# A change to a kernel

A Trainium2 kernel in raw Bass. Each change is traced through the code before it is run; then its result is given, and at the end why.

## The inputs

From the reference program:

~~~python
kernel_name = 'mk_gnn_preln_d4_gnn_r16_2e2a41'
~~~

The reference program's inputs, by name, type and shape:

~~~text
x: float32 [625, 768]
src: int32 [10000]
dst: int32 [10000]
edge_type_3: int32 [10000]
node_type_3: int32 [625]
L0_gnn_W1: float32 [768, 2048]
L0_gnn_a1_src: float32 [4, 512]
L0_gnn_a1_dst: float32 [4, 512]
L0_gnn_b1: float32 [2048]
L0_gnn_W2: float32 [2048, 768]
L0_gnn_a2_src: float32 [1, 768]
L0_gnn_a2_dst: float32 [1, 768]
L0_gnn_b2: float32 [768]
L1_gnn_W1: float32 [768, 2048]
L1_gnn_att_src1: float32 [4, 512]
L1_gnn_att_dst1: float32 [4, 512]
L1_gnn_b1: float32 [2048]
L1_gnn_W2: float32 [2048, 768]
L1_gnn_att_src2: float32 [1, 768]
L1_gnn_att_dst2: float32 [1, 768]
L1_gnn_b2: float32 [768]
L2_gnn_node_emb: float32 [3, 128]
L2_gnn_w_rel1: float32 [3, 896, 896]
L2_gnn_w_root1: float32 [896, 896]
L2_gnn_b1: float32 [896]
L2_gnn_w_rel2: float32 [3, 896, 768]
L2_gnn_w_root2: float32 [896, 768]
L2_gnn_b2: float32 [768]
L2_gnn_w_rel3: float32 [3, 768, 768]
L2_gnn_w_root3: float32 [768, 768]
L2_gnn_b3: float32 [768]
L3_gnn_W1: float32 [768, 768]
L3_gnn_a_src1: float32 [8, 96]
L3_gnn_a_dst1: float32 [8, 96]
L3_gnn_b1: float32 [768]
L3_gnn_W2: float32 [768, 768]
L3_gnn_a_src2: float32 [1, 768]
L3_gnn_a_dst2: float32 [1, 768]
L3_gnn_b2: float32 [768]
~~~

## The kernel

This version passes the check below. Parts that the changes do not touch are left out, as marked.

~~~python
import numpy as np
import concourse.bass as bass
from concourse import mybir
from contextlib import ExitStack
F32, F32R, F16, BF16 = mybir.dt.float32, mybir.dt.float32r, mybir.dt.float16, mybir.dt.bfloat16
U16, I32 = mybir.dt.uint16, mybir.dt.int32
ALU, ACT, AX = mybir.AluOpType, mybir.ActivationFunctionType, mybir.AxisListType
N, D, E, R, TD = 625, 768, 10000, 3, 128
NT = 5
P = N // NT
NP = 628
HC = NP // 2
ET = E // P
EG = 1
NG = ET // EG
SLOTS = 7
MOST = -(-ET // SLOTS)
ETP = SLOTS * MOST
LOADED = 5
BACK = 3
KW = 125
NW = R * N // KW
NB = 18
SP2 = N + 1
DOTS = 2 * NT
BANK = 512
BANKS = 8
STAGED, SPLIT = 3 * 384, 5 * 384
LOADS = 4
WMAX = 384
SLOPE, EPS, ABSENT, FLOOR = 0.2, 1e-5, -1e37, -1e30
PASSES = ((0, 0), (0, 1), (1, 0))
EARLY_K = 4
FIRST_MATRIX = {1: ("project", 1, 0, 256), 2: ("relation", 1, 0, 0, 384), 3: ("project", 3, 0, 384)}
EXACT = 4096.0
CLONES = 2
GAT_HEADS = {0: (4, 512), 1: (4, 512), 3: (8, 96)}
RGCN_IN = {1: 7, 2: 7, 3: 6}
RGCN_CHUNKS = {1: ((0, 384), (384, 256), (640, 256)), 2: ((0, 384), (384, 384)), 3: ((0, 384), (384, 384))}
AGAIN_AFTER = {(0, 1): (0, 1), (0, 2): (2, 3), (1, 0): (4,)}
SCRATCH = 512
class Signals:
    def __init__(self, sems, known):
        self.sems, self.known, self.counts, self.seen = sems, known, dict.fromkeys(sems, 0), {}
    def up(self, name, *key, by=1):
        self.counts[name] += by
        self.seen[key] = (name, self.counts[name])
        return self.sems[name], by
    def same(self, key, *other):
        self.seen[other] = self.seen[key]
    def at(self, *key):
        name, value = self.known.get(key, (next(iter(self.sems)), 1))
        return self.sems[name], value
def groups(w):
    return ((0, 4, 256), (4, 1, 256)) if w <= 256 else ((0, 2, BANK), (2, 2, BANK), (4, 1, BANK))
def tick(l, h, t, lag=3):
    if t == 0:
        yield ("mask_rows", l, h, 0)
    if 0 <= t < NT:
        yield ("score_rows", l, h, t)
    if t + 1 < NT:
        yield ("mask_rows", l, h, t + 1)
    if 1 <= t <= NT:
        yield ("softmax", l, h, t - 1)
    if lag <= t < NT + lag:
        yield ("attention_T", l, h, t - lag)
def normalized(l, d):
    yield ("norm_T", l, d)
    yield ("norm_in", l, d)
def rows_of(s):
    yield ("rows", s)
    yield ("rows_lo", s)
    yield ("dots", s, 0, DOTS)
def wide_heads(l):
    heads = 4
    def chunk(h, i):
        return ("project", l, 2 * h + i, 256)
    def scored(h, d):
        yield ("mask_rows", l, h, d)
        yield ("score_rows", l, h, d)
        if d:
            yield ("softmax", l, h, d - 1)
    if l == 0:
        tiles = [(i, k) for i in range(2) for k in range(6)]
        def k_tile():
            i, k = tiles.pop(0)
            yield ("part", chunk(0, i), k, k + 1)
            yield ("split", chunk(0, i), k + 1)
            if k == 5:
                yield ("rows", chunk(0, i))
# ... lines 91 to 204 left out
def gat_steps(l):
# ... lines 206 to 231 left out
            if t >= 3:
                yield ("attention_T", l, (t - 3) // NT, (t - 3) % NT)
            if d == 2 and h + 1 < heads:
                yield ("spread", l, h + 1)
            if h and d == 4:
                yield ("aggregate", l, h - 1, 0)
            if h > 1 and d == 0:
                yield ("aggregate_rest", l, h - 2, 0)
            if h > 1 and d == 1:
                yield ("elu", l, h - 2, 0)
        h = heads - 1
        yield from (("aggregate", l, h, 0), ("aggregate_rest", l, h, 0), ("elu", l, h, 0), ("elu_sum", l, h, 0), ("elu_high", l, h, 0))
    else:
        yield from wide_heads(l)
    h = heads
    for c in range(3):
        yield ("project2", l, c, 256)
        yield from rows_of(("project2", l, c, 256))
    yield from (("score_sum", l, h), ("spread", l, h), ("scores", l, h))
    for t in range(NT + 2):
        yield from tick(l, h, t, 2)
        if l == 1 and t == 1:
            yield ("split_to", FIRST_MATRIX[2], STAGED // WMAX)
        if t >= 4:
            yield ("output", l, t - 4)
            if t > 4 and l != 3:
                yield from normalized(l + 1, t - 5)
    if l == 3:
        yield ("output", l, 3)
        yield ("output", l, 4)
        return
    if l == 1:
        yield ("pick_rows",)
    yield ("output", l, 3)
# ... lines 266 to 340 left out
    def begin(s, tiles):
        if s in FIRST_MATRIX.values():
            out["early", s] = tiles[:EARLY_K]
    for l, (heads, dh) in GAT_HEADS.items():
        w1, w2 = I[f"W1_{l}"], I[f"W2_{l}"]
        rows = 128 if l < 3 else 96
# ... lines 347 to 375 left out
def build(nc, I, out, known):
    ctx = ExitStack()
    with ctx:
        STEPS = list(steps())
        tiles_of, _ = weight_tiles(I)
        first_tile, W, begun, wend = {}, [], {}, {}
# ... lines 382 to 390 left out
        def ring(columns):
            wide = next(first_tile[s] for s in STEPS if s[0] == "relation")
            at_col, before = [], []
            for n in range(len(W)):
                size = 256 if n < wide else WMAX
                i = (n if n < wide else n - wide) % (columns // size)
                at_col.append(i * size)
                over = [m for m in range(max(0, n - 16), n)
                        if at_col[m] < i * size + size and i * size < at_col[m] + (256 if m < wide else WMAX)]
                before.append(over[-1] if over else None)
            return at_col, before
        stage_col, stage_before = ring(STAGED)
        pair_col, pair_before = ring(SPLIT)
        def staged(n):
            _, rows, w = W[n]
            return stage[:rows, stage_col[n]:stage_col[n] + w]
        def pair(n, part, w=None):
            _, rows, width = W[n]
            return pairs[:rows, part, pair_col[n]:pair_col[n] + (w or width)]
# ... lines 410 to 441 left out
        sems = {n: ctx.enter_context(nc.semaphore(n)) for n in names + dmas}
        G = Signals(sems, known)
        up, at = G.up, G.at
        base = -(-nc.sbuf_base // 32) * 32
        def sb(name, shape, dt, off):
            off = -(-off // 32) * 32
            return nc.alloc_sbuf_tensor_at(name, shape, dt, offset=base + off)
        tile_b = 2 * NP * 4
        XB = sb("XB", [128, 7, 2, NP], F32R, 0)
        o1 = 7 * tile_b
        XA = sb("XA", [128, 9, 2, NP], F32R, o1)
        og = o1 + 9 * tile_b
        def sg(name, shape, dt, size):
            nonlocal og
            t = sb(name, shape, dt, og)
            og += -(-size // 32) * 32
            return t
        Hg = sg("Hg", [P, NT, 2, 1024], F32R, NT * 2 * 1024 * 4)
        AT = sg("AT", [P, NT, 2, NP], F32R, NT * 2 * NP * 4)
# ... lines 461 to 469 left out
        asp = sg("asp", [P, 2, 8, NT], F32, 2 * 8 * NT * 4)
        asq = sg("asq", [P, 2, NT], F32, 2 * NT * 4)
# ... lines 472 to 481 left out
        MT = sb("MT", [128, R, NT, NP], F32R, ol); ol += R * NT * NP * 4
# ... lines 483 to 486 left out
        def sl(name, shape, dt, size):
            nonlocal ol
            t = sb(name, shape, dt, ol)
            ol += -(-size // 32) * 32
            return t
# ... lines 492 to 498 left out
        def sc(name, shape, dt, size):
            nonlocal oc
            t = sb(name, shape, dt, oc)
            oc += -(-size // 32) * 32
            return t
        CW = R * N + 1
# ... lines 505 to 545 left out
        def sa(name, shape, dt, size):
            nonlocal oa
            t = sb(name, shape, dt, oa)
            oa += -(-size // 32) * 32
            return t
# ... lines 551 to 587 left out
        x_scr = nc.dram_tensor("x_scratch", [3, N, D], F32).ap()
        cr_scr = nc.dram_tensor("relation_counts", [N * R, N], U16).ap()
        deg_scr = nc.dram_tensor("relation_degrees", [N * R], F32).ap()
        cn_scr = nc.dram_tensor("edge_counts", [N, NP], U16).ap()
        ps = ctx.enter_context(nc.psum_tensor("ps", [128, BANKS * BANK], F32))
        fill_of, place, user = {}, [], {}
        def slot(q):
            s0 = place[q] * BANK
            return ps[:, s0:min(s0 + 2 * BANK, BANKS * BANK)]
        def halves(q, rows, n=HC):
            return slot(q).rearrange("p (c n) -> p c n", c=2)[:rows, :, :n]
        def pitched(q):
            return slot(q)[:P, :NT * 128].rearrange("p (j c) -> p j c", j=NT)[:, :, :P]
        def h2(ap):
            return ap.rearrange("p (c n) -> p c n", c=2)
        def source(s):
            if s[0] == "project":
                return [(XB, k, 128) for k in range(6)]
            if s[0] == "project2":
                if s[1] == 3:
                    return [(XA, k, 96) for k in range(8)]
                return [(XA, k, 128) if k < 9 else (XB, k - 9, 128) for k in range(16)]
            return [((XB if s[1] == 2 else XA), k, 128) for k in range(RGCN_IN[s[1]])]
        def source_ready(s, k):
            if s[0] == "project":
                return ("input lo", s[1], NT - 1)
            if s[0] == "project2":
                return ("x2 lo", s[1], k) if s[1] == 3 else ("x2 lo", s[1], k // 4, k % 4)
            if s[1] == 1:
                return ("embed lo",) if k == 6 else ("input lo", 2, NT - 1)
            c = next(c for c, (f0, w) in enumerate(RGCN_CHUNKS[s[1] - 1]) if f0 <= 128 * k < f0 + w)
            return ("stage lo", s[1] - 1, c, k - RGCN_CHUNKS[s[1] - 1][c][0] // 128)
        def row_dest(s, s0, n, part, w):
            if s[0] == "project":
                c0 = s[2] * w % 1024
                return Hg[:, s0:s0 + n, part, c0:c0 + w]
            if s[0] == "project2":
                return Hg[:, s0:s0 + n, part, s[2] * w:s[2] * w + w]
            return Hl[:rows_in(s, s0), s0:s0 + n, s[3], part, :w]
        def copied(s):
            return s[0] == "project" and s[-1] == 256
        def psum_rows(q, n, pitch, w, rows=P):
            return slot(q)[:rows, :n * pitch].rearrange("p (n c) -> p n c", n=n)[:, :, :w]
        def rows_in(s, t):
            return P + CLONES if s[0] == "relation" and t == NT - 1 else P
        def att_of(l, h):
            return XB if l == 3 and h % 2 else AT
        gat_projects = [s[1] for s in STEPS if s[0] == "rows" and s[1][0] in ("project", "project2")]
        narrow_projects = [s for s in gat_projects if s[0] == "project" and s[-1] == 256]
        def pieces(s):
            if s[0] == "project" and s[1] == 3:
                return [(4 * s[2] + i, 96 * i, 96) for i in range(4)]
            return [(s[2] if s[0] == "project2" else s[2] % 2, 0, s[3])]
        def last_piece(s):
            _, l, h = s
            heads = GAT_HEADS[l][0]
            if h == heads:
                return ("project2", l, 2, 256)
            return ("project", l, 2 * h + 1, 256) if l < 3 else ("project", l, h // 4, 384)
# ... lines 647 to 661 left out
        def agg_key(l, h, f):
            return (l, h, f) if l < 3 else (l, h)
        def x2_place(l, h, f):
            if l == 3:
                return XA, h
            i = 4 * h + f
            return (XA, i) if i < 9 else (XB, i - 9)
        block = ctx.enter_context(nc.Block())
        @block.tensor
        def _(pe):
# ... lines 672 to 674 left out
            def acquire(*key, banks=2):
# ... lines 676 to 683 left out
                for last_user in sorted({user[b] for b in mine if b in user}):
                    pe.wait_ge(*at("free", last_user))
                for b in mine:
                    user[b] = q
                return q
            pe.wait_ge(*at("ident",))
            for s in STEPS:
                kind = s[0]
                if kind in ("project", "project2", "relation", "part", "early", "late"):
                    k_from, k_to = ((0, EARLY_K) if kind in ("early", "late") else
                                    s[2:] if kind == "part" else (begun.get(s, 0), None))
                    if kind in ("part", "early", "late"):
                        s = s[1]
                    w = s[-1]
                    src = source(s)
                    gs = groups(w)
                    mine = range(len(gs) - 1) if kind == "early" else (
                        range(len(gs) - 1, len(gs)) if kind == "late" else range(len(gs)))
                    qs = ([fill_of["rows", s, g] for g in range(len(gs))] if k_from else
                          [fill_of["rows", s, g] for g in range(len(gs) - 1)] if kind == "late" else [])
                    waited = None
                    for k0 in range(k_from, k_to or len(src), 2):
                        block_k = range(k0, min(k0 + 2, k_to or len(src)))
                        for g in mine:
                            s0, ns, pitch = gs[g]
                            if k0 == 0:
                                qs.append(acquire("rows", s, g, banks=-(-ns * pitch // BANK)))
                                if kind in ("part", "early", "late"):
                                    held.update(range(place[qs[g]], place[qs[g]] - (-ns * pitch // BANK)))
                            for k in block_k:
                                X, xi, rows = src[k]
                                n = first_tile[s] + k
                                if g == len(gs) - 1 and k == 0 and s[:2] == ("relation", 1):
                                    pe.wait_ge(*at("clones in"))
                                if g == mine[0]:
                                    ready = source_ready(s, k)
                                    if kind == "early":
                                        ready = (*ready[:2], NT - 2)
                                    if ready != waited:
                                        waited = ready
                                        pe.wait_ge(*at(*waited))
                                    pe.wait_ge(*at("weights lo", n))
                                for t in range(ns):
                                    m = rows_in(s, s0 + t)
                                    o = slot(qs[g])[:m, t * pitch:t * pitch + w]
                                    for i, (a, b) in enumerate(PASSES):
                                        last = mm(o, X[:rows, xi, a, P * (s0 + t):P * (s0 + t) + m],
                                                  pair(n, b),
                                                  start=k == 0 and i == 0 and t * pitch % BANK == 0,
                                                  stop=k == len(src) - 1 and i == 2, skip_group_check=True)
                                if g == len(gs) - 1 and k < block_k[-1]:
                                    last.then_inc(*up("weights_used", "weights used", n))
                            if block_k[-1] == len(src) - 1:
                                last.then_inc(*up("psum_filled", "filled", "rows", s, g))
                        if block_k[-1] == len(src) - 1:
                            G.same(("filled", "rows", s, len(gs) - 1), "weights used", n)
                        elif kind != "early":
                            last.then_inc(*up("weights_used", "weights used", n))
                elif kind == "rows" and s[1][0] != "combine_rows":
                    for g, (s0, ns, pitch) in enumerate(groups(s[1][-1])):
                        first_bank = place[fill_of["rows", s[1], g]]
                        held.difference_update(range(first_bank, first_bank - (-ns * pitch // BANK)))
                elif kind == "spread":
                    q = acquire(*s)
                    pe.wait_ge(*at("scores col", *s[1:]))
                    hb = heads_order[s[1:]] % 2
                    for j in range(NT):
                        last = nc.tensor.transpose(slot(q)[:P, 128 * j:128 * j + P],
                                                   asad[:, hb, 0, j:j + 1].to_broadcast([P, P]), ident[:P, :P])
                    last.then_inc(*up("psum_filled", "filled", *s))
                elif kind in ("attention_T", "mean_T"):
                    M = prob if kind == "attention_T" else mean
                    d = s[-1]
                    q = acquire(*s)
                    pe.wait_ge(*at("rows ready", *s))
                    for j in range(NT):
                        m = P + CLONES if kind == "mean_T" and j == NT - 1 else P
                        last = nc.tensor.transpose(slot(q)[:m, 128 * j:128 * j + P], M[:, d, P * j:P * j + m],
                                                   ident[:P, :P])
                    last.then_inc(*up("psum_filled", "filled", *s))
                elif kind == "degrees":
                    q = acquire(*s)
                    pe.wait_ge(*at("inverse degrees"))
                    for j in range(NT):
                        last = nc.tensor.transpose(slot(q)[:, 128 * j:128 * j + P],
                                                   inv[:, j, s[1]:s[1] + 1].to_broadcast([P, 128]), ident[:P, :P])
                    last.then_inc(*up("psum_filled", "filled", *s))
                elif kind == "repeats":
                    q = acquire(*s)
                    pe.wait_ge(*at("ones"))
                    for d in range(NT):
                        pe.wait_ge(*at("repeats in", d))
                        for c in range(2):
                            last = mm(halves(q, 128)[:, c, :], ones16[:, :], repeats[:, d, HC * c:HC * c + HC],
                                      start=d == 0, stop=d == NT - 1)
                    last.then_inc(*up("psum_filled", "filled", *s))
                elif kind in ("aggregate", "aggregate_rest"):
                    _, l, h, f = s
# ... lines 782 to 786 left out
                    for c in ((0, 1) if l < 3 else (0,) if first_half else (1,)):
                        if f == 0:
                            pe.wait_ge(*at("att lo", l, h, 2 + 2 * c))
                        for t in range(NT):
                            for i, (a, b) in enumerate(PASSES):
# ... lines 792 to 794 left out
                    if l < 3 or not first_half:
                        last.then_inc(*up("psum_filled", "filled", *key))
                elif kind == "output":
                    _, l, d = s
                    q = acquire(*s)
                    pe.wait_ge(*at("att lo", l, GAT_HEADS[l][0], d))
                    for c in range(2):
                        for t in range(NT):
# ... lines 803 to 806 left out
                        if c == 0 and (l, d) == (3, NT - 1):
                            last.then_inc(*up("psum_filled", "filled first half", *s))
                    last.then_inc(*up("psum_filled", "filled", *s))
                elif kind == "norm_T":
                    q = acquire(*s)
                    pe.wait_ge(*at("norm rows", *s[1:]))
                    rows = hn if s[1] else h_first[:, s[2]]
                    for k in range(6):
                        c0 = k * P if k < 3 else BANK + (k - 3) * P
                        last = nc.tensor.transpose(slot(q)[:, c0:c0 + P], rows[:, 128 * k:128 * k + 128], ident[:P, :P])
                    if s[1] == 2:
                        pe.wait_ge(*at("picks"))
                        for k in range(6):
                            c0 = 3 * P + 1 + CLONES * k
                            last = mm(slot(q)[:, c0:c0 + CLONES], rows[:, 128 * k:128 * k + 128],
                                      pickc[:, s[2], :], start=True, stop=True, skip_group_check=True)
                    last.then_inc(*up("psum_filled", "filled", *s))
                elif kind == "bounds":
                    q = acquire(*s, banks=6)
                    pe.wait_ge(*at("touched"))
                    for side in range(2):
                        for w in range(NB):
                            c0 = (place[q] + 3 * side + w // 6) * BANK + NG * (w % 6)
                            last = nc.tensor.transpose(ps[:1, c0:c0 + NG], touch[:, 1 + side, w:w + 1],
                                                       ident[:NG, :NG])
                    last.then_inc(*up("psum_filled", "filled", *s))
                elif kind == "count" and s[1] < 0:
                    pe.wait_ge(*at("bounds"))
                    _, passes = nc.values_load_multi_w_load_instructions(
                        bounds[0:1, 0, :NW + 1], engines=[mybir.EngineType.PE], min_val=0, max_val=NW * MOST)
                elif kind == "degree_T":
                    q = acquire(*s)
                    pe.wait_ge(*at("relation counts", NW - 1))
                    nc.tensor.transpose(slot(q)[:NW, :KW], deg[:, :], ident[:P, :P]).then_inc(
                        *up("psum_filled", "filled", *s))
                elif kind == "count":
# ... lines 843 to 944 left out
                        last.then_inc(*up("psum_filled", "filled", "combine_tile", c, d, r))
# ... lines 946 to 950 left out
            def load_weights(upto):
                while loaded[0] < min(upto, len(W)):
                    n = loaded[0]
                    ap = W[n][0]
                    if stage_before[n] is not None:
                        sp.wait_ge(*at("weights lo", stage_before[n]))
                    sp.dma_start(staged(n), ap).then_inc(
                        *up(f"weight_in{n % LOADS}", "weights in", n, by=16))
                    loaded[0] += 1
# ... lines 960 to 1006 left out
        def _(pool):
            split = [0]
            def split_lo(upto):
                while split[0] < min(upto, len(W)):
                    n = split[0]
                    pool.wait_ge(*at("weights hi", n))
                    nc.gpsimd.tensor_tensor(pair(n, 1), staged(n), pair(n, 0).bitcast(F32), ALU.subtract).then_inc(
                        *up("weights_lo", "weights lo", n))
                    split[0] += 1
# ... lines 1016 to 1043 left out
            def log_mask(again, d, whole, b):
                pool.wait_ge(*at("log counts", again, d))
                nc.gpsimd.tensor_tensor(lnc[:, d, :N], lnc[:, d, :N], whole[:, b, :N], ALU.add).then_inc(
                    *up("log_mask", "mask", again, d))
            for s in STEPS:
# ... lines 1049 to 1061 left out
                elif kind == "graph":
                    d = s[1]
                    pool.wait_ge(*at("edge counts", d))
                    nc.gpsimd.tensor_scalar(lnc[:, d, :N], cn[:, d % 2, :N], 0.0, ABSENT, ALU.is_equal,
                                            ALU.mult).then_inc(*up("pool_step", "absent", False, d))
                    pool.wait_ge(*at("absent", False, d))
                    pool.wait_ge(*at("self loops", d))
                    nc.gpsimd.tensor_scalar(lnc[:, d, P * d:P * d + P], diag[:, d % 2, :], 0.0, ABSENT, ALU.is_equal,
# ... lines 1070 to 1083 left out
        def _(act):
            A = nc.scalar.activation
            split = [0]
            def split_hi(upto):
                while split[0] < min(upto, len(W)):
                    n = split[0]
                    act.wait_ge(*at("weights in", n))
                    if pair_before[n] is not None:
                        act.wait_ge(*at("weights used", pair_before[n]))
                    A(pair(n, 0), staged(n), ACT.Copy).then_inc(
                        *up("weights_hi", "weights hi", n))
                    split[0] += 1
            def load_x(i):
# ... lines 1097 to 1108 left out
                if kept:
                    act.wait_ge(*at("x stored", i - 5))
                act.dma_start(xl[:, i % 2, c0:c0 + w], src[P * d:P * d + P, c0:c0 + w]).then_inc(
                    *up(f"x_in{i % 2}", "x in", i, by=16))
            def load_vectors(i):
                s = gat_projects[i]
                if i >= 2:
                    act.wait_ge(*at("vectors read", i - 2))
                w = s[3]
                for v, name in enumerate(("a1", "a2")[s[0] == "project2"] + x for x in ("src", "dst")):
                    src = I[f"{name}_{s[1]}"][s[2] * w:s[2] * w + w]
                    act.dma_start(ab[:, i % 2, v, :w], src.partition_broadcast(P)).then_inc(
                        *up(f"att_vec{i % 2}", "vectors in", i, v, by=16))
            def store_x(i, ap, dst):
                act.dma_start(dst, ap).then_inc(*up(f"x_out{i % 2}", "x stored", i, by=16))
            def norm_rows(n, x_ap):
                b = n % 2
                act.wait_ge(*at("norm shift", n))
                l, d = norm_list[n]
                if l:
                    act.wait_ge(*at("filled", "norm_T", *norm_list[n - 1]))
                A(hn[:, :] if l else h_first[:, d], x_ap, ACT.Relu, bias=nb[:, b, :], scale=rstd[:, b, :]).then_inc(
                    *up("norm_rows", "norm rows", *norm_list[n]))
            def row_hi(s, w):
                for g, (s0, ns, pitch) in enumerate(groups(w)):
                    act.wait_ge(*at("filled", "rows", s, g))
                    q = fill_of["rows", s, g]
                    A(row_dest(s, s0, ns, 0, w), psum_rows(q, ns, pitch, w, rows_in(s, s0)), ACT.Copy).then_inc(
                        *up("hi_ready", "rows hi", s, g))
                    if copied(s):
                        i = narrow_projects.index(s)
                        if i and g == 0:
                            act.wait_ge(*at("full read", i - 1))
                        if s[1] and s[2] == g == 0:
                            act.wait_ge(*at("x and bias", xr["output", s[1] - 1, NT - 1]))
                        A(full[:, s0:s0 + ns, :], psum_rows(q, ns, pitch, w), ACT.Copy).then_inc(
                            *up("hi_ready", "rows full", s, g))
                        G.same(("rows full", s, g), "free", q)
            def log_self(d):
                b, wb = d % 2, 1 - d % 2
                act.wait_ge(*at("edge counts", d))
                if d >= 2:
                    act.wait_ge(*at("mask", False, d - 2))
                A(cw[:, wb, :N], cn[:, b, :N], ACT.Ln, bias=tiny[:, :]).then_inc(
                    *up("log_counts", "log edges", d))
                act.wait_ge(*at("self loops", d))
                act.wait_ge(*at("log edges", d))
                A(cw[:, wb, P * d:P * d + P], diag[:, b, :], ACT.Ln, bias=tiny[:, :]).then_inc(
                    *up("log_counts", "log counts", False, d))
            def log_counts(again, d, whole):
                act.wait_ge(*at("at least one", again, d))
                A(whole[:, d % 2, :N], whole[:, d % 2, :N], ACT.Ln).then_inc(
                    *up("log_counts", "log counts", again, d))
            def transposed_hi(s, dest, name):
                d = s[-1]
                act.wait_ge(*at("filled", *s))
                A(dest[:P, 0:NT, 0, P * d:P * d + P], pitched(fill_of[s]), ACT.Copy).then_inc(
                    *up("att_hi", name + " hi", *s[1:]))
# ... lines 1167 to 1170 left out
            for s in STEPS:
# ... lines 1172 to 1179 left out
                elif kind == "count" and s[1] >= 0:
# ... lines 1181 to 1185 left out
                    A(cr[:, w % 2, :].rearrange("p (c n) -> p c n", c=2), halves(q, P, SP2 // 2), ACT.Copy,
                      accum_out=deg[:, w:w + 1]).then_inc(*up("count_rows", "relation counts", w))
                    G.same(("relation counts", w), "free", q)
                elif kind == "graph":
                    log_self(s[1])
                elif kind == "norm_in":
                    l, d = s[1:]
                    q = fill_of["norm_T", l, d]
                    X = XA if l == 2 else XB
# ... lines 1195 to 1211 left out
                elif kind == "scores":
                    l, h = s[1:]
                    n = heads_order[s[1:]]
                    act.wait_ge(*at("filled", "spread", l, h))
                    if n:
                        prev = soft_order[(*list(heads_order)[n - 1], NT - 1)]
                        act.wait_ge(*at("leaky rows", prev))
                    for i, scale in enumerate((1.0, SLOPE)):
                        A(asb[:, i, :N].rearrange("p (j c) -> p j c", j=NT), pitched(fill_of["spread", l, h]), ACT.Copy,
                          scale=scale).then_inc(*up("score_rows", "scores", n, i))
                    G.same(("scores", n, 1), "score rows", l, h)
                    G.same(("scores", n, 1), "free", fill_of["spread", l, h])
# ... lines 1224 to 1367 left out
        def _(dve):
            V = nc.vector
            last_tile = None
            junks, picks_done = [0], [0]
            def stats(n, x_ap):
                b = n % 2
                if n >= 2:
                    dve.wait_ge(*at("norm scale", n - 2))
                for i in range(2):
                    V.bn_stats(bns[:, b, i, :], x_ap[:, 384 * i:384 * i + 384]).then_inc(
                        *up("dve_step", "half stats", n, i))
                dve.wait_ge(*at("half stats", n, 1))
                V.bn_aggr(mv[:, b, :], bns[:, b, :, :].rearrange("p a c -> p (a c)")).then_inc(
                    *up("norm_stats", "norm stats", n))
            bound_steps = iter(range(50))
            def step(instruction):
                key = ("bounds step", next(bound_steps))
                instruction.then_inc(*up("bounds_step", *key))
                dve.wait_ge(*at(*key))
            def minus_hi(out_ap, whole, hi_ap):
                return V.tensor_tensor(out_ap, whole, hi_ap.bitcast(F32), ALU.subtract)
            def finish_tile():
                nonlocal last_tile
                if last_tile is not None:
                    X, xi, m, b, hi, lo = last_tile
                    dve.wait_ge(*at(*hi))
                    if lo[0] == "stage lo":
                        V.scalar_tensor_tensor(out=X[:, xi, 1, :], in0=rl[:, b, :], scalar=0.0,
                                               in1=X[:, xi, 0, :].bitcast(F32), op0=ALU.max,
                                               op1=ALU.subtract).then_inc(*up("x2_lo", *lo))
                    else:
                        minus_hi(X[:m, xi, 1, :], rl[:m, b, :], X[:m, xi, 0, :]).then_inc(*up("x2_lo", *lo))
                last_tile = None
            def transposed_lo(s, dest, name):
                d = s[-1]
                dve.wait_ge(*at(name + " hi", *s[1:]))
                c = slice(P * d, P * d + P)
                minus_hi(dest[:P, 0:NT, 1, c], pitched(fill_of[s]), dest[:P, 0:NT, 0, c]).then_inc(
                    *up("att_lo", name + " lo", *s[1:]))
                G.same((name + " lo", *s[1:]), "free", fill_of[s])
            def sum_relations(d):
# ... lines 1409 to 1413 left out
                T = V.tensor_tensor
# ... lines 1415 to 1425 left out
            def pick_columns(out_of, rows, n, picked=picked):
                for j in range(CLONES):
                    k = picks_done[0]
                    picks_done[0] += 1
                    if k >= 2:
                        dve.wait_ge(*at("pick", k - 2))
                    V.tensor_tensor_reduce(out=picked[:n, k % 2, :N], in0=rows, in1=pick[:n, j, :N], scale=1.0,
                                           scalar=0.0, op0=ALU.mult, op1=ALU.add, accum_out=out_of(j)).then_inc(
                        *up("stage_step", "pick", k))
                return "pick", picks_done[0] - 1
# ... lines 1436 to 1460 left out
            def score_pads(again):
                V.memset(asb[:, :, N:NP], 0.0).then_inc(*up("graph", "score pad", again))
                V.memset(lnc[:, :, N:NP], FLOOR).then_inc(*up("graph", "mask pad", again))
                dve.wait_ge(*at("mask pad", again))
            def mask_again(d):
                if d == 0:
                    dve.wait_ge(*at("stage lo", 2, 1, 2))
                    score_pads(True)
                    dve.wait_ge(*at("graph in"))
                counts = cg_four[:, d, :N] if d < NT - 1 else cg_last[:, :N]
                V.tensor_scalar(lnc[:, d, :N], counts, 0.0, ABSENT, ALU.is_equal, ALU.mult).then_inc(
                    *up("graph", "absent", True, d))
                if d >= 2:
                    dve.wait_ge(*at("mask", True, d - 2))
                V.tensor_scalar(cw_again[:, d % 2, :N], counts, 1.0, None, ALU.max).then_inc(
                    *up("graph", "at least one", True, d))
# ... lines 1477 to 1482 left out
            for s in STEPS:
# ... lines 1484 to 1491 left out
                elif kind == "norm_in":
                    l, d = s[1:]
                    q = fill_of["norm_T", l, d]
                    X = XA if l == 2 else XB
# ... lines 1496 to 1602 left out
                elif kind == "degree_T":
                    dve.wait_ge(*at("filled", *s))
                    V.tensor_copy(deg_T[:, :], slot(fill_of[s])[:NW, :KW]).then_inc(
                        *up("count_step", "degree columns"))
                    G.same(("degree columns",), "free", fill_of[s])
# ... lines 1608 to 1617 left out
                elif kind == "repeats":
                    n = iter(range(20))
                    def note(instruction):
                        key = ("repeat", next(n))
                        instruction.then_inc(*up("repeat_step", *key))
                        dve.wait_ge(*at(*key))
# ... lines 1624 to 1626 left out
                    dve.wait_ge(*at("filled", *s))
                    V.tensor_scalar(h2(marked[:, :]), halves(fill_of[s], 128), 1.0, None, ALU.min).then_inc(
                        *up("repeat_step", "marked"))
                    G.same(("marked",), "free", fill_of[s])
# ... lines 1631 to 1642 left out
                elif kind == "rows_lo":
                    s = s[1]
                    kind = s[0]
                    w = s[-1]
                    if kind == "relation" and s[1:3] == (1, 0) and s[3]:
                        count_columns(s[3])
                    for g, (s0, ns, pitch) in enumerate(groups(w)):
                        q = fill_of["rows", s, g]
                        rows = psum_rows(q, ns, pitch, w, rows_in(s, s0))
                        if copied(s):
                            dve.wait_ge(*at("rows full", s, g))
                            rows = full[:, s0:s0 + ns, :]
                        else:
                            dve.wait_ge(*at("rows hi", s, g))
                        last = minus_hi(row_dest(s, s0, ns, 1, w), rows, row_dest(s, s0, ns, 0, w))
                        last.then_inc(*up("lo_ready", "rows lo", s, g))
                        if kind == "relation":
                            G.same(("rows lo", s, g), "free", q)
                elif kind == "dots":
                    s, first_dot, last_dot = s[1:]
                    w = s[-1]
                    i = gat_projects.index(s)
                    if first_dot == 0:
                        dve.wait_ge(*at("vectors in", i, 1))
                    for g, (s0, ns, pitch) in enumerate(groups(w)):
                        q = fill_of["rows", s, g]
                        rows = full[:, s0:s0 + ns, :] if copied(s) else psum_rows(q, ns, pitch, w)
                        for t in range(ns):
                            for part, c0, pw in pieces(s):
                                for v in range(2):
                                    if not first_dot <= 2 * (s0 + t) + v < last_dot:
                                        continue
                                    j = junks[0]
                                    junks[0] += 1
                                    if j >= 2:
                                        dve.wait_ge(*at("dot", j - 2))
                                    V.tensor_tensor_reduce(
                                        out=junk[:, j % 2, :pw], in0=rows[:, t, c0:c0 + pw],
                                        in1=ab[:, i % 2, v, c0:c0 + pw], scale=1.0, scalar=0.0, op0=ALU.mult,
                                        op1=ALU.add, accum_out=asp[:, v, part, s0 + t:s0 + t + 1]).then_inc(
                                        *up("rows_used", "dot", j))
                        if copied(s):
                            G.same(("dot", junks[0] - 1), "full read", narrow_projects.index(s))
                        else:
                            G.same(("dot", junks[0] - 1), "free", q)
                    if last_dot == DOTS:
                        G.same(("dot", junks[0] - 1), "vectors read", i)
                        G.same(("dot", junks[0] - 1), "dots", s)
                elif kind == "score_sum":
                    l, h = s[1:]
                    n = heads_order[s[1:]]
                    hb = n % 2
                    heads = GAT_HEADS[l][0]
                    dve.wait_ge(*at("dots", last_piece(s)))
                    if n >= 2:
                        dve.wait_ge(*at("filled", "spread", *list(heads_order)[n - 2]))
                    if h == heads:
                        V.tensor_tensor(asq[:, :, :], asp[:, :, 0, :], asp[:, :, 1, :], ALU.add).then_inc(
                            *up("scores_step", "two parts", l))
                        dve.wait_ge(*at("two parts", l))
                        V.tensor_tensor(asad[:, hb, :, :], asq[:, :, :], asp[:, :, 2, :], ALU.add).then_inc(
                            *up("scores_step", "scores col", l, h))
                    elif l < 3:
                        V.tensor_tensor(asad[:, hb, :, :], asp[:, :, 0, :], asp[:, :, 1, :], ALU.add).then_inc(
                            *up("scores_step", "scores col", l, h))
                    else:
                        V.tensor_copy(asad[:, hb, :, :], asp[:, :, h, :]).then_inc(
                            *up("scores_step", "scores col", l, h))
                    dve.wait_ge(*at("scores col", l, h))
                    if n >= 2:
                        prev = list(heads_order)[n - 2]
                        dve.wait_ge(*at("leaky rows", soft_order[(*prev, NT - 1)]))
                    V.tensor_scalar(ad8[:, hb, :], asad[:, hb, 1, :], 1 - SLOPE, None, ALU.mult).then_inc(
                        *up("scores_step", "target scores", l, h))
                elif kind == "mask_rows":
                    l, h, d = s[1:]
                    n = soft_order[s[1:]]
                    dve.wait_ge(*at("score rows", l, h))
                    dve.wait_ge(*at("target scores", l, h))
                    if n >= NT:
                        dve.wait_ge(*at("filled", "attention_T", *list(soft_order)[n - NT]))
# ... lines 1724 to 1742 left out
                elif kind == "elu":
# ... lines 1744 to 1748 left out
                    dve.wait_ge(*at("elu exp", n))
                    V.tensor_scalar(mn[:m, n % 2, :], mn[:m, n % 2, :], 1.0, -1.0, ALU.min, ALU.add).then_inc(
                        *up("elu_step", "elu min", n))
                elif kind == "elu_sum":
# ... lines 1753 to 1757 left out
                    dve.wait_ge(*at("b1 in", l))
                    dve.wait_ge(*at("elu min", n))
                    V.scalar_tensor_tensor(out=h2(rl[:m, n % 2, :]), in0=halves(q, m), scalar=b1t[:m, bcol:bcol + 1],
                                           in1=h2(mn[:m, n % 2, :]), op0=ALU.add, op1=ALU.max).then_inc(
# ... lines 1762 to 1804 left out
                elif kind == "embed_operands":
                    dve.wait_ge(*at("emb in"))
                    V.tensor_copy(ntf[:, :], nti[:, :]).then_inc(*up("embed", "types float"))
                    V.memset(nth[:, N:NP].bitcast(F32), 0.0).then_inc(*up("embed", "types pad"))
                    dve.wait_ge(*at("relation ids"))
                    V.tensor_copy(rid[:, :], rii[:, :]).then_inc(*up("embed", "ids float"))
                    V.tensor_copy(emh[:, 0, :], emf[:, :]).then_inc(*up("embed", "emb hi"))
# ... lines 1812 to 1877 left out
                        dve.wait_ge(*at("filled", "combine_tile", c, d, r))
# ... lines 1879 to 1897 left out
                    dve.wait_ge(*at("filled", "combine_tile", 1, NT - 1, R - 1))
# ... lines 1899 to 1901 left out
def describe(nc, inputs):
    arrays = {}
    for name, a in inputs.items():
        arrays[name] = nc.dram_tensor(f"in_{name}", a.shape, mybir.dt.from_np(a.dtype), kind="ExternalInput").ap()
    return arrays, nc.dram_tensor("out_x", (N, D), F32, kind="ExternalOutput").ap()
# ... lines 1907 to 1916 left out
        rows = 128 if l < 3 else 96
# ... lines 1918 to 1927 left out
def kernel(**inputs):
    import concourse.bacc as bacc
    from concourse.bass_utils import run_bass_kernel_spmd
    arrays = laid_out({n: np.asarray(a) for n, a in inputs.items()})
    known = {}
    for _ in range(2):
        nc = bacc.Bacc("TRN2", target_bir_lowering=False, num_devices=1, dynamic_dma_scratch_size=SCRATCH)
        I, out = describe(nc, arrays)
        known = build(nc, I, out, known)
    r = run_bass_kernel_spmd(nc, [{f"in_{n}": a for n, a in arrays.items()}], core_ids=[0])
    return r.results[0]["out_x"]
~~~

## The check

Each version is built for the chip and then run in the instruction-level simulator with its race detector on. The run must end, and the outputs must be finite and agree with the reference within bounds. A version can fail by a data race, a semaphore race, a deadlock, NaN or inf, wrong values, a read of memory that it has not written, or a refusal by the build. The simulator fills memory that was never written with NaN and refuses most reads of bytes that still belong to an earlier tile.

## Change 1, to the kernel above

~~~diff
--- before.py
+++ after.py
@@ -34,6 +34,7 @@
 FIRST_MATRIX = {1: ("project", 1, 0, 256), 2: ("relation", 1, 0, 0, 384), 3: ("project", 3, 0, 384)}
 EXACT = 4096.0
 CLONES = 2
+BY_ROWS = 4
 GAT_HEADS = {0: (4, 512), 1: (4, 512), 3: (8, 96)}
 RGCN_IN = {1: 7, 2: 7, 3: 6}
 RGCN_CHUNKS = {1: ((0, 384), (384, 256), (640, 256)), 2: ((0, 384), (384, 384)), 3: ((0, 384), (384, 384))}
@@ -244,10 +245,12 @@
     else:
         yield from wide_heads(l)
     h = heads
-    for c in range(3):
+    for c in range(2):
         yield ("project2", l, c, 256)
         yield from rows_of(("project2", l, c, 256))
-    yield from (("score_sum", l, h), ("spread", l, h), ("scores", l, h))
+    last = ("project2", l, 2, 256)
+    yield from (("part_sum", l), last, ("rows", last), ("dots", last, 0, DOTS), ("score_sum", l, h), ("rows_lo", last))
+    yield from (("spread", l, h), ("scores", l, h))
     for t in range(NT + 2):
         yield from tick(l, h, t, 2)
         if l == 1 and t == 1:
@@ -702,6 +705,8 @@
                     qs = ([fill_of["rows", s, g] for g in range(len(gs))] if k_from else
                           [fill_of["rows", s, g] for g in range(len(gs) - 1)] if kind == "late" else [])
                     waited = None
+                    by_rows = s[0] == "project2" and s[2] == 2
+                    k_to = len(src) - BY_ROWS if by_rows else k_to
                     for k0 in range(k_from, k_to or len(src), 2):
                         block_k = range(k0, min(k0 + 2, k_to or len(src)))
                         for g in mine:
@@ -739,6 +744,25 @@
                             G.same(("filled", "rows", s, len(gs) - 1), "weights used", n)
                         elif kind != "early":
                             last.then_inc(*up("weights_used", "weights used", n))
+                    if by_rows:
+                        block_k = range(len(src) - BY_ROWS, len(src))
+                        for g, (s0, ns, pitch) in enumerate(gs):
+                            for t in range(ns):
+                                for k in block_k:
+                                    X, xi, rows = src[k]
+                                    n = first_tile[s] + k
+                                    if s0 + t == 0:
+                                        pe.wait_ge(*at(*source_ready(s, k)))
+                                        pe.wait_ge(*at("weights lo", n))
+                                    for i, (a, b) in enumerate(PASSES):
+                                        last = mm(slot(qs[g])[:P, t * pitch:t * pitch + w],
+                                                  X[:rows, xi, a, P * (s0 + t):P * (s0 + t) + P], pair(n, b),
+                                                  start=False, stop=k == block_k[-1] and i == 2, skip_group_check=True)
+                                    if s0 + t == NT - 1 and k < block_k[-1]:
+                                        last.then_inc(*up("weights_used", "weights used", n))
+                                last.then_inc(*up("psum_filled", "row filled", s, s0 + t))
+                            G.same(("row filled", s, s0 + ns - 1), "filled", "rows", s, g)
+                        G.same(("row filled", s, NT - 1), "weights used", n)
                 elif kind == "rows" and s[1][0] != "combine_rows":
                     for g, (s0, ns, pitch) in enumerate(groups(s[1][-1])):
                         first_bank = place[fill_of["rows", s[1], g]]
@@ -1656,7 +1680,7 @@
                             dve.wait_ge(*at("rows hi", s, g))
                         last = minus_hi(row_dest(s, s0, ns, 1, w), rows, row_dest(s, s0, ns, 0, w))
                         last.then_inc(*up("lo_ready", "rows lo", s, g))
-                        if kind == "relation":
+                        if kind == "relation" or s[:1] == ("project2",) and s[2] == 2:
                             G.same(("rows lo", s, g), "free", q)
                 elif kind == "dots":
                     s, first_dot, last_dot = s[1:]
@@ -1668,6 +1692,8 @@
                         q = fill_of["rows", s, g]
                         rows = full[:, s0:s0 + ns, :] if copied(s) else psum_rows(q, ns, pitch, w)
                         for t in range(ns):
+                            if s[0] == "project2" and s[2] == 2:
+                                dve.wait_ge(*at("row filled", s, min(s0 + t | 1, NT - 1)))
                             for part, c0, pw in pieces(s):
                                 for v in range(2):
                                     if not first_dot <= 2 * (s0 + t) + v < last_dot:
@@ -1683,11 +1709,16 @@
                                         *up("rows_used", "dot", j))
                         if copied(s):
                             G.same(("dot", junks[0] - 1), "full read", narrow_projects.index(s))
-                        else:
+                        elif s[0] != "project2" or s[2] < 2:
                             G.same(("dot", junks[0] - 1), "free", q)
                     if last_dot == DOTS:
                         G.same(("dot", junks[0] - 1), "vectors read", i)
                         G.same(("dot", junks[0] - 1), "dots", s)
+                elif kind == "part_sum":
+                    l = s[1]
+                    dve.wait_ge(*at("dots", ("project2", l, 1, 256)))
+                    V.tensor_tensor(asq[:, :, :], asp[:, :, 0, :], asp[:, :, 1, :], ALU.add).then_inc(
+                        *up("scores_step", "two parts", l))
                 elif kind == "score_sum":
                     l, h = s[1:]
                     n = heads_order[s[1:]]
@@ -1697,8 +1728,6 @@
                     if n >= 2:
                         dve.wait_ge(*at("filled", "spread", *list(heads_order)[n - 2]))
                     if h == heads:
-                        V.tensor_tensor(asq[:, :, :], asp[:, :, 0, :], asp[:, :, 1, :], ALU.add).then_inc(
-                            *up("scores_step", "two parts", l))
                         dve.wait_ge(*at("two parts", l))
                         V.tensor_tensor(asad[:, hb, :, :], asq[:, :, :], asp[:, :, 2, :], ALU.add).then_inc(
                             *up("scores_step", "scores col", l, h))
~~~

### Trace

1. The diff, in order.
   - `BY_ROWS = 4` is a new constant.
   - Step list: `project2` c=0,1 keep `rows_of`. Then come `part_sum`, the c=2 matrix, `rows`, `dots`, `score_sum`, `rows_lo`, `spread`, `scores`.
   - PE main loop: for c=2, `k_to` becomes `len(src) - 4`.
   - PE new block: the last four K tiles run row tile by row tile. It increments `psum_filled` under "row filled", with aliases for "filled" and "weights used".
   - DVE `rows_lo`: "free" of the c=2 banks is now "rows lo".
   - DVE `dots`: c=2 waits on "row filled" and no longer gives "free".
   - DVE `part_sum`: forms `asq` from `asp` parts 0 and 1. `score_sum` loses that instruction.

2. K coverage. For l=0,1, `source` gives 16 tiles, so the first phase runs k0 = 0,2,..,10 (k 0 to 11) and the new block runs k 12 to 15. For l=3 there are 8 tiles: first k 0 to 3, then 4 to 7. No tile is doubled or skipped. `k_to` is never 0, so `k_to or len(src)` does not fall back. `block_k[-1] == len(src) - 1` is never true in the first phase, so the old "filled" increment is skipped and the `elif kind != "early"` line signals "weights used" for k = 1,3,..,11. The even tiles get theirs at the last group.

3. Accumulation flags. `groups(256)` is ((0,4,256),(4,1,256)), so tiles 0,1 share bank 0 of the slot, 2,3 share bank 1, and 4 has its own bank. The first phase sets `start` at k=0, i=0 for t=0,2 and for group 1. Tile 1's first matmul finds its bits cleared and overwrites. The new block uses `start=False` everywhere, so every later product adds where the bit is set, as the Trainium skill's PSUM page states. No other matmul with `start` reaches these banks in between. Each output gets 16×3 or 8×3 products. The sum is complete.

4. Could PE write a bank while DVE reads it? The DVE wait is `min(s0 + t | 1, NT - 1)`. `+` binds before `|`, giving t=0→1, 1→1, 2→3, 3→3, 4→min(5,4)=4. DVE reads bank 0 only after rows 0 and 1 are full, bank 1 after row 3, and the last bank after row 4. PE has then left that bank. The index rounding is exactly what the bank sharing demands.

5. "Filled" for ACT. `G.same(("row filled", s, s0 + ns - 1), "filled", "rows", s, g)` gives g=0 row 3 and g=1 row 4. If the count before the matrix is v, the rows are v+1..v+5, g=0 waits v+4, g=1 waits v+5. Only PE raises `psum_filled`, and matmuls complete in program order, so the values are unambiguous.

6. Weight residency. Four tiles must be resident together. `SPLIT // 256` = 1920 // 256 = 7 slots before the first relation tile, and 1920 // 384 = 5 after. In l=0,1, tile 15 needs slot predecessor 8 to be used, and that is signalled in the first phase. In l=3, tile 7 needs predecessor 2, also in the first phase. The staging ring is released by "weights lo", not by PE, so it does not hold. ACT may prefetch a later tile and wait for tile 12's use. PE reaches that with weights already split and needs nothing later from ACT. No cycle appears. `split_limit` is left out and its value cannot be read.

7. Release of weights. At row tile 4, k=12,13,14 raise `weights_used` after pass i=2, and k=15 is aliased to "row filled" 4. Earlier readers of the same tile precede in matmul order. No instruction receives two increments, since k=15 is excluded by `k < block_k[-1]`.

8. Source waits. `source_ready` is waited at row tile 0 for each of the four k, as is "weights lo". Rows 1 to 4 come later on the same queue. Consumers that wait on ("filled","rows",s,1) before reusing XA or XB still get the last matmul of the matrix.

9. `part_sum`. It waits for "dots" of `("project2", l, 1, 256)`, a key set because `rows_of` passes `last_dot == DOTS`. `pieces` gives part `s[2]`, so c=0 and c=1 wrote `asp` parts 0 and 1, and c=2 writes part 2, disjoint from what it reads. `score_sum` still waits for "two parts", then adds part 2 after waiting "dots" of `last_piece` = c 2. The old `asq` readers of the previous layer were waited for through "scores col". All these values are the same as before.

10. "Free" of the c=2 banks. The readers are ACT `row_hi`, DVE dots and DVE `minus_hi`. "rows lo" waits for "rows hi", and the dots stand before it on DVE's strict FIFO; moreover `score_sum` waits for the last dot before `rows_lo`. So every reader is finished when "rows lo" is raised. In `rows_lo`, `s = s[1]` precedes the new condition, so `s[:1] == ("project2",)` matches. c=0,1 keep "dot" as "free".

11. Does the new order make a cycle? PE `spread` waits for "scores col" and perhaps for "free" of some bank. `acquire` is partly left out. DVE does dots, score_sum, rows_lo with needs: "vectors in" (a DMA that ACT issues), "row filled" (PE, earlier), "filled spread" and "leaky rows" of two heads back, "rows hi" (ACT, before its `scores`). None depends on the new `spread`. It drains.

12. Can ACT and DVE read one PSUM bank together? After row 3, ACT's `A(row_dest(...), psum_rows(...))` reads banks 0 and 1, while DVE dots for t=0..3 read the same banks with no wait on "rows hi". Before the change, "rows hi" stood in front through `rows_lo`. The Trainium skill's PSUM page counts even read against read as a collision on the chip. As data, two reads do not conflict. The values would be right unless the checker applies the bank rule to reads too, which no printed line settles. This is the one opening.

13. Hg completeness for `output`: PE waits for "att lo", which DVE raises after `rows_lo` in its queue, as before, since `rows_lo` precedes all `mask_rows` of the head. The low parts are therefore written in time.

14. Weighing. Arithmetic, signals, rings and bank release all hold. The riskiest new access is the DVE dot read of PSUM ahead of "rows hi": against PE it is closed by `dve.wait_ge(*at("row filled", s, min(s0 + t | 1, NT - 1)))`; against ACT it is a read beside a read. A bank-conflict report for that pair is the main alternative. The forecast is a pass.

Verdict before the run: it passes the check (chance of passing: 71 in 100).

### Result

The version failed with a data race.

~~~text
PsumBankConflict: PSUM bank conflict (core 0): Activation READ(ps) and the earlier DVE READ(ps) both use PSUM bank 0, partitions 0-31, and nothing orders them: the earlier instruction is DVE instruction #706 and engine Activation is only synchronized with DVE instructions through #676.
Prior Instruction I-20225 : DVE TENSOR_TENSOR_REDUCE wait:S[rows_used]>=102 out=[dt.bfloat16@junk_66_set+384:[[768, 125], [1, 256]], dt.float32@asp_60_set+51:[[80, 125], [1, 1]]] in=[dt.float32@ps_set+256:[[4096, 125], [1, 256]], dt.float32@ab_56_set+384:[[1536, 125], [1, 256]], 0, 1] isa_opcode=174 verify=True op_name=TENSOR_TENSOR_REDUCE rd1_en=True subdim=0 shape=CustomDveShape.TTSS imm2=0.0 row=1 perf_max=0 stateful=False 
Current Instruction I-15282 : ACT Activation wait:S[psum_filled]>=87 out=[dt.float32r@Hg_51_set+512:[[10240, 125], [2048, 4], [1, 256]]] in=[dt.float32@ps_set:[[4096, 125], [1, 1024]], 0, 1, 0] func=ActivationFunctionType.Copy  update:S[hi_ready]++1
~~~

## Trying a fix

Step 12 names this fault. Activation's `psum_filled>=87` read is `row_hi` group 0, bank 0; DVE #706 is the dot with v=1, t=1 at `ps_set+256`. ACT must wait for each group's last dot; making `dots` wait for "rows hi" would lose their early start.

~~~diff
--- before.py
+++ after.py
@@ -1158,4 +1158,6 @@
                     act.wait_ge(*at("filled", "rows", s, g))
                     q = fill_of["rows", s, g]
+                    if s[0] == "project2" and s[2] == 2:
+                        act.wait_ge(*at("row dots", s, g))
                     A(row_dest(s, s0, ns, 0, w), psum_rows(q, ns, pitch, w, rows_in(s, s0)), ACT.Copy).then_inc(
                         *up("hi_ready", "rows hi", s, g))
@@ -1712,4 +1714,6 @@
                         elif s[0] != "project2" or s[2] < 2:
                             G.same(("dot", junks[0] - 1), "free", q)
+                        else:
+                            G.same(("dot", junks[0] - 1), "row dots", s, g)
                     if last_dot == DOTS:
                         G.same(("dot", junks[0] - 1), "vectors read", i)
~~~

Each ACT copy of c=2 now follows its group's last dot, and `rows_lo` still follows "rows hi", so no two readers share a bank unordered. The new risk is a cycle if ACT issues the vectors after `row_hi`; the reported dot already preceded that copy, which speaks against it. The PE rows need only weights split earlier. A pass is likely, though left-out ACT steps and later layers remain unseen. Chance of passing: 86 in 100.

The patched version passed the check.

The run confirms that "row dots" orders the reported pair and that the added wait closes no cycle here; the patched version was not run on a chip. It cures the fault, giving up the overlap of each c=2 ACT copy with its own group's dots; the early dots stay. "The PE rows need only weights split earlier" is too narrow: `pe.wait_ge(*at(*source_ready(s, k)))` also gates them.

## Why change 1 failed

The deciding rule is the Trainium skill's, on its PSUM page: two engines may not use one bank × quadrant at once, reads against reads included. In the passing kernel `rows_lo` came before `dots`, and its `dve.wait_ge(*at("rows hi", s, g))` held the dots behind ACT's read. A chip is exposed too: where the reads overlap, that page reports status 1004 and wrong data. This kernel on a chip: not run.

The trace in hindsight. Step 12 found the exact pair, then underrated it: "As data, two reads do not conflict" and "no printed line settles" whether reads count. It weighed the pair only as data and left the checker's rule open. The printed check does not name PSUM bank conflicts, so it left open whether reads count; but the page that the step itself cites counts reads against reads, and the result reports this pair under data race.

Step 14 repeated the error by calling it "a read beside a read" and forecasting a pass. Step 4 is right, but it clears the banks only against PE. Step 10 shows that all readers finish before "free"; it does not order ACT's copy against the dots. The counts in steps 2, 5 and 6 hold on recount.

To carry over. When a change moves a PSUM access ahead of a wait on another engine, check that access against every other engine's access to the same bank and quadrant, reads against reads included, and find the wait, or chain of waits, that orders each pair.
